# Scalar-engine share of the one-hot marks: distances and marks scheduled two lookup jobs ahead of the tensor engine

A Trainium2 kernel in raw Bass, reviewed for correctness before it was run.

## The reference

~~~python
import numpy as np
import jax
import jax.numpy as jnp
def _softmax(x, axis=-1):
    return jax.nn.softmax(x, axis=axis)
def _gelu(x):
    return jax.nn.gelu(x, approximate=True)
def _silu(x):
    return jax.nn.silu(x)
def _sigmoid(x):
    return jax.nn.sigmoid(x)
def _layernorm(x, axis=-1, eps=1e-05):
    m = jnp.mean(x, axis=axis, keepdims=True)
    v = jnp.var(x, axis=axis, keepdims=True)
    return (x - m) / jnp.sqrt(v + eps)
def _scatter_add(tgt, idx, src, axis=0):
    return tgt.at[idx].add(src)
def _segment_sum(src, seg, n):
    return jax.ops.segment_sum(src, seg, n)
kernel_name = 'mk_dlrm_tower_d1_rec_r8_637d7f'
def setup_inputs(seed: int=0):
    np.random.seed(seed)
    _w = jnp.asarray
    def _rec_inputs():
        import jax
        import jax.numpy as jnp
        _tk = jax.random.key(seed)
        dense_ctx = jax.random.normal(jax.random.fold_in(_tk, 190), (512, 16), jnp.float32)
        ids = jnp.stack([jax.random.randint(jax.random.fold_in(_tk, 200 + f), (512,), 0, v, jnp.int32) for f, v in enumerate([1250, 1000, 1000, 1250, 12500, 12500, 1250, 125000, 1000, 12500, 1250, 1250, 1000, 1250, 12500, 1000, 12500, 1000, 1000, 1250, 1250, 12500, 1000, 1000, 1250, 1000, 12500])], axis=1)
        tbl_0 = 0.05 * jax.random.normal(jax.random.fold_in(_tk, 500 + 0), (1250, 128), jnp.float32)
        tbl_1 = 0.05 * jax.random.normal(jax.random.fold_in(_tk, 500 + 1), (1000, 128), jnp.float32)
        tbl_2 = 0.05 * jax.random.normal(jax.random.fold_in(_tk, 500 + 2), (1000, 128), jnp.float32)
        tbl_3 = 0.05 * jax.random.normal(jax.random.fold_in(_tk, 500 + 3), (1250, 128), jnp.float32)
        tbl_4 = 0.05 * jax.random.normal(jax.random.fold_in(_tk, 500 + 4), (12500, 128), jnp.float32)
        tbl_5 = 0.05 * jax.random.normal(jax.random.fold_in(_tk, 500 + 5), (12500, 128), jnp.float32)
        tbl_6 = 0.05 * jax.random.normal(jax.random.fold_in(_tk, 500 + 6), (1250, 128), jnp.float32)
        tbl_7 = 0.05 * jax.random.normal(jax.random.fold_in(_tk, 500 + 7), (125000, 128), jnp.float32)
        tbl_8 = 0.05 * jax.random.normal(jax.random.fold_in(_tk, 500 + 8), (1000, 128), jnp.float32)
        tbl_9 = 0.05 * jax.random.normal(jax.random.fold_in(_tk, 500 + 9), (12500, 128), jnp.float32)
        tbl_10 = 0.05 * jax.random.normal(jax.random.fold_in(_tk, 500 + 10), (1250, 128), jnp.float32)
        tbl_11 = 0.05 * jax.random.normal(jax.random.fold_in(_tk, 500 + 11), (1250, 128), jnp.float32)
        tbl_12 = 0.05 * jax.random.normal(jax.random.fold_in(_tk, 500 + 12), (1000, 128), jnp.float32)
        tbl_13 = 0.05 * jax.random.normal(jax.random.fold_in(_tk, 500 + 13), (1250, 128), jnp.float32)
        tbl_14 = 0.05 * jax.random.normal(jax.random.fold_in(_tk, 500 + 14), (12500, 128), jnp.float32)
        tbl_15 = 0.05 * jax.random.normal(jax.random.fold_in(_tk, 500 + 15), (1000, 128), jnp.float32)
        tbl_16 = 0.05 * jax.random.normal(jax.random.fold_in(_tk, 500 + 16), (12500, 128), jnp.float32)
        tbl_17 = 0.05 * jax.random.normal(jax.random.fold_in(_tk, 500 + 17), (1000, 128), jnp.float32)
        tbl_18 = 0.05 * jax.random.normal(jax.random.fold_in(_tk, 500 + 18), (1000, 128), jnp.float32)
        tbl_19 = 0.05 * jax.random.normal(jax.random.fold_in(_tk, 500 + 19), (1250, 128), jnp.float32)
        tbl_20 = 0.05 * jax.random.normal(jax.random.fold_in(_tk, 500 + 20), (1250, 128), jnp.float32)
        tbl_21 = 0.05 * jax.random.normal(jax.random.fold_in(_tk, 500 + 21), (12500, 128), jnp.float32)
        tbl_22 = 0.05 * jax.random.normal(jax.random.fold_in(_tk, 500 + 22), (1000, 128), jnp.float32)
        tbl_23 = 0.05 * jax.random.normal(jax.random.fold_in(_tk, 500 + 23), (1000, 128), jnp.float32)
        tbl_24 = 0.05 * jax.random.normal(jax.random.fold_in(_tk, 500 + 24), (1250, 128), jnp.float32)
        tbl_25 = 0.05 * jax.random.normal(jax.random.fold_in(_tk, 500 + 25), (1000, 128), jnp.float32)
        tbl_26 = 0.05 * jax.random.normal(jax.random.fold_in(_tk, 500 + 26), (12500, 128), jnp.float32)
        _rk = jax.random.fold_in(_tk, 7)
        W_top1 = 0.0521996 * jax.random.normal(jax.random.fold_in(_tk, 801), (367, 512), jnp.float32)
        W_top2 = 0.0441942 * jax.random.normal(jax.random.fold_in(_tk, 802), (512, 256), jnp.float32)
        W_top3 = 0.0625 * jax.random.normal(jax.random.fold_in(_tk, 803), (256, 1), jnp.float32)
        b_top1 = jnp.zeros((512,), jnp.float32)
        b_top2 = jnp.zeros((256,), jnp.float32)
        return (dense_ctx, ids, tbl_0, tbl_1, tbl_2, tbl_3, tbl_4, tbl_5, tbl_6, tbl_7, tbl_8, tbl_9, tbl_10, tbl_11, tbl_12, tbl_13, tbl_14, tbl_15, tbl_16, tbl_17, tbl_18, tbl_19, tbl_20, tbl_21, tbl_22, tbl_23, tbl_24, tbl_25, tbl_26, W_top1, b_top1, W_top2, b_top2, W_top3)
    dense_ctx, ids, tbl_0, tbl_1, tbl_2, tbl_3, tbl_4, tbl_5, tbl_6, tbl_7, tbl_8, tbl_9, tbl_10, tbl_11, tbl_12, tbl_13, tbl_14, tbl_15, tbl_16, tbl_17, tbl_18, tbl_19, tbl_20, tbl_21, tbl_22, tbl_23, tbl_24, tbl_25, tbl_26, W_top1, b_top1, W_top2, b_top2, W_top3 = _rec_inputs()
    def _L0_rec_setup():
        import jax, jax.numpy as jnp
        import numpy as np
        key = jax.random.key(seed)
        B, F, D = (2048, 27, 128)
        inputs = jax.random.normal(key, (B, F, D), dtype=jnp.float32)
        return {'inputs': inputs, 'num_feas': F}
    _L0_rec_all = _L0_rec_setup()
    _L0_rec_in = {k: v for k, v in _L0_rec_all.items() if k in ()}
    del _L0_rec_all
    return {'dense_ctx': dense_ctx, 'ids': ids, 'tbl_0': tbl_0, 'tbl_1': tbl_1, 'tbl_2': tbl_2, 'tbl_3': tbl_3, 'tbl_4': tbl_4, 'tbl_5': tbl_5, 'tbl_6': tbl_6, 'tbl_7': tbl_7, 'tbl_8': tbl_8, 'tbl_9': tbl_9, 'tbl_10': tbl_10, 'tbl_11': tbl_11, 'tbl_12': tbl_12, 'tbl_13': tbl_13, 'tbl_14': tbl_14, 'tbl_15': tbl_15, 'tbl_16': tbl_16, 'tbl_17': tbl_17, 'tbl_18': tbl_18, 'tbl_19': tbl_19, 'tbl_20': tbl_20, 'tbl_21': tbl_21, 'tbl_22': tbl_22, 'tbl_23': tbl_23, 'tbl_24': tbl_24, 'tbl_25': tbl_25, 'tbl_26': tbl_26, 'W_top1': W_top1, 'b_top1': b_top1, 'W_top2': W_top2, 'b_top2': b_top2, 'W_top3': W_top3}
def reference(dense_ctx, ids, tbl_0, tbl_1, tbl_2, tbl_3, tbl_4, tbl_5, tbl_6, tbl_7, tbl_8, tbl_9, tbl_10, tbl_11, tbl_12, tbl_13, tbl_14, tbl_15, tbl_16, tbl_17, tbl_18, tbl_19, tbl_20, tbl_21, tbl_22, tbl_23, tbl_24, tbl_25, tbl_26, W_top1, b_top1, W_top2, b_top2, W_top3):
    import jax
    import jax.numpy as jnp
    def _L0_rec_ref(inputs, num_feas):
        import jax, jax.numpy as jnp
        import numpy as np
        dot_products = jnp.einsum('bnd,bmd->bnm', inputs, inputs)
        r, c = np.tril_indices(num_feas, k=-1)
        flat_interactions = dot_products[:, c, r]
        return flat_interactions
    e = jnp.stack([tbl_0[ids[:, 0]], tbl_1[ids[:, 1]], tbl_2[ids[:, 2]], tbl_3[ids[:, 3]], tbl_4[ids[:, 4]], tbl_5[ids[:, 5]], tbl_6[ids[:, 6]], tbl_7[ids[:, 7]], tbl_8[ids[:, 8]], tbl_9[ids[:, 9]], tbl_10[ids[:, 10]], tbl_11[ids[:, 11]], tbl_12[ids[:, 12]], tbl_13[ids[:, 13]], tbl_14[ids[:, 14]], tbl_15[ids[:, 15]], tbl_16[ids[:, 16]], tbl_17[ids[:, 17]], tbl_18[ids[:, 18]], tbl_19[ids[:, 19]], tbl_20[ids[:, 20]], tbl_21[ids[:, 21]], tbl_22[ids[:, 22]], tbl_23[ids[:, 23]], tbl_24[ids[:, 24]], tbl_25[ids[:, 25]], tbl_26[ids[:, 26]]], axis=1)
    z = _L0_rec_ref(e, 27)
    z = z.reshape(z.shape[0], -1)
    h = jnp.concatenate([z, dense_ctx], axis=1)
    h = jnp.maximum(h @ W_top1 + b_top1, 0.0)
    h = jnp.maximum(h @ W_top2 + b_top2, 0.0)
    y = h @ W_top3
    return y
_drawn_inputs = setup_inputs
def setup_inputs(seed=0):
    import zlib
    import numpy as np
    out = dict(_drawn_inputs(seed))
    spreads = {'b_top1': (0.0, 0.1), 'b_top2': (0.0, 0.1)}
    factors = {}
    for name, (base, spread) in spreads.items():
        noise = np.random.default_rng([zlib.crc32(name.encode()), seed]).standard_normal(out[name].shape)
        drawn = base * np.exp(spread * noise) if base else spread * noise
        out[name] = jnp.asarray(drawn.astype(out[name].dtype))
    for name, factor in factors.items():
        out[name] = (out[name] * factor).astype(out[name].dtype)
    return out
~~~

## The kernel before

This version passed the check below.

~~~python
from contextlib import ExitStack
import concourse.bass as bass
from concourse import mybir
F32 = mybir.dt.float32
F32R = mybir.dt.float32r
I32 = mybir.dt.int32
ALU = mybir.AluOpType
ACT = mybir.ActivationFunctionType
B, F, D = 512, 27, 128
DENSE, H1, H2 = 16, 512, 256
P = 128
STRIP = 32
BANK = 512
M1, M2 = H1 // P, H2 // P
TILES = [(b, P) for b in range(0, B, P)]
TP = 125
TP_EVEN = TP // 16 * 16
FOUND = [(1, 0, 8), (2, 0, 8), (8, 0, 8), (12, 0, 8), (15, 0, 8), (17, 0, 8),
         (18, 128, 8), (22, 128, 8), (23, 128, 8), (25, 128, 8), (0, 128, 10), (3, 128, 10)]
JOBS = [(s0, B - s0) for _, s0, _ in FOUND]
CHUNKS = [c for _, _, c in FOUND]
MOST = max(CHUNKS)
NEEDED = [len([1 for s0, _ in JOBS if s0 <= b0]) for b0, _ in TILES]
MARK_SIZE = 1024
def chunks(n):
    return 1 << (MARK_SIZE // n).bit_length() - 1
UNITS = [(j, c, c + chunks(n)) for j, (_, n) in enumerate(JOBS) for c in range(0, CHUNKS[j], chunks(n))]
def units_of(j):
    return [u for u in UNITS if u[0] == j]
HALF = [units_of(j)[(len(units_of(j)) + 1) // 2][1] for j in range(len(JOBS))]
def chunks_in(j, h):
    return (0, HALF[j]) if h == 0 else (HALF[j], CHUNKS[j])
def units_in(j, h):
    return [u for u in units_of(j) if (u[1] >= HALF[j]) == bool(h)]
HELPED = 12
BY_ACT = [u for u in UNITS if u[0] < HELPED and u[2] == CHUNKS[u[0]]]
BY_DVE = [u for u in UNITS if u not in BY_ACT]
MB = 8
MARK_BUFS, RAW_BUFS, SPLIT_BUFS, ROW_BUFS = MB, 3, 3, 2
def through(units, j):
    return len([u for u in units if u[0] <= j])
def highs(j, h):
    return h + 1 if j == 0 else j + 2
PLACES = [f for f in range(F) if f not in [x for x, _, _ in FOUND]] + [f for f, _, _ in FOUND[::-1]]
def place_of(j):
    return F - 1 - j
N_GATHERED = [F - n for n in NEEDED]
SLOTS = max(N_GATHERED)
AT_ID = [sum(N_GATHERED[:i]) for i in range(len(TILES))]
PER_BANK = BANK // P
F_PITCH = -(-F // PER_BANK) * PER_BANK
GROUPS = [[range(g, min(g + PER_BANK, ng)) for g in range(0, ng, PER_BANK)] for ng in N_GATHERED]
RING_BANKS = 3
K_STEPS = (F - 1) // 2
PAIRS = F * K_STEPS
BLOCKS = -(-(PAIRS + DENSE) // P)
PAIRS_IN = [min(P, PAIRS - c * P) for c in range(BLOCKS)]
K_IN = [min(P, PAIRS + DENSE - c * P) for c in range(BLOCKS)]
DENSE_AT = PAIRS_IN[-1]
PART_BLOCKS = [[0], list(range(1, BLOCKS))]
EARLY = P // K_STEPS + 1
MIDDLE = EARLY + (F - EARLY) // 2
WARM_FIRST = 8
WARM_SECOND = 6
GRAM_PARTS = 4
def steps():
    turns = [[("turn", i, g) for g in range(len(GROUPS[i]))] for i in range(len(TILES))]
    halves = [("find", j, h) for j in range(NEEDED[0], len(JOBS)) for h in range(2)]
    def gram(i, between):
        out = []
        for q in range(GRAM_PARTS):
            out += [("gram", i, q)] + between[q]
        return out
    def l1(i):
        return [("l1", i, m) for m in range(M1)]
    def l2(i):
        return [("l2", i, m) for m in range(M2)]
    order = []
    for j in range(NEEDED[0]):
        order += [("find", j, 0), ("find", j, 1)] + turns[0][j:j + 1]
    order += turns[0][NEEDED[0]:]
    h, t = halves, turns[1]
    order += gram(0, [h[0:1], h[1:2], h[2:3], h[3:4]])
    order += t[0:1] + h[4:6] + [("pairs", 0, 0), ("pairs", 0, 1)] + t[1:2] + l1(0) + h[6:8] + t[2:3] + h[8:10] + t[3:4]
    order += h[10:]
    t = turns[2]
    order += gram(1, [[("l2", 0, 0)], [("l2", 0, 1)], [], t[0:1]])
    order += [("l3", 0)] + t[1:2] + [("pairs", 1, 0), ("pairs", 1, 1)] + l1(1) + t[2:3] + l2(1) + t[3:] + [("l3", 1)]
    t = turns[3]
    order += gram(2, [[], t[0:1], [], t[1:2]])
    order += [("pairs", 2, 0), ("pairs", 2, 1)] + l1(2) + t[2:3] + l2(2) + [("l3", 2)] + t[3:]
    order += gram(3, [[], [], [], []])
    order += [("pairs", 3, 0), ("pairs", 3, 1)] + l1(3) + l2(3) + [("l3", 3)]
    return order
STEPS = steps()
RING = [s for s in STEPS if s[0] != "gram" and s[:1] + s[2:] != ("find", 1)]
FIRST_RING = len([s for s in STEPS[:STEPS.index(("gram", 0, 0))] if s in RING])
MOVED = [s for s in RING if s[0] in ("find", "turn")]
TURNS = [s for s in STEPS if s[0] == "turn"]
LAST_OF = [max(e for e, s in enumerate(MOVED)
               if (s[1] == i if s[0] == "turn" else JOBS[s[1]][0] <= TILES[i][0])) for i in range(len(TILES))]
def marks_order():
    made, used, before = 0, 0, []
    for s in STEPS:
        n = min(len(UNITS), used + MARK_BUFS)
        before.append(UNITS[made:n])
        made = max(made, n)
        if s[0] == "find":
            used += len(units_in(s[1], s[2]))
    return before
def build(nc, ids, found_ids, tables, w1, w2, small, denseT, out):
    ctx = ExitStack()
    with ctx:
        def sb(name, shape, dt=F32):
            return ctx.enter_context(nc.sbuf_tensor(name, shape, dt))
        def pb(name, shape):
            return ctx.enter_context(nc.psum_tensor(name, shape, F32))
        def sem(name):
            return ctx.enter_context(nc.semaphore(name))
        ids_sb = sb("ids_sb", [P, sum(N_GATHERED)], I32)
        rows = sb("rows", [P, ROW_BUFS, SLOTS, D])
        rowsT = sb("rowsT", [P, B, F_PITCH])
        rowsT_f = rowsT[:, :, :].rearrange("p b f -> p f b")
        raw = sb("raw", [TP, RAW_BUFS, MOST * D])
        high = sb("high", [TP, SPLIT_BUFS, MOST * D], F32R)
        low = sb("low", [TP, SPLIT_BUFS, MOST * D], F32R)
        fids = sb("fids", [len(FOUND), B], I32)
        fids_r = sb("fids_r", [P, B], F32R)
        pick = sb("pick", [P, len(FOUND), P], F32R)
        row_no_i = {c: sb(f"row_no_i{c}", [P, c], I32) for c in sorted(set(CHUNKS))}
        row_no = {c: sb(f"row_no{c}", [P, c]) for c in sorted(set(CHUNKS))}
        away = sb("away", [TP, MARK_SIZE])
        marks = sb("marks", [TP, MARK_BUFS, MARK_SIZE], F32R)
        gram = sb("gram", [P, F + K_STEPS, STRIP])
        pairs = sb("pairs", [P, F, K_STEPS])
        pairs_flat = pairs[:, :, :].rearrange("p a k -> p (a k)")
        zT = sb("zT", [P, BLOCKS, B])
        w1_sb = sb("w1_sb", [P, BLOCKS, H1])
        w2_sb = sb("w2_sb", [P, M1, H2])
        small_sb = sb("small_sb", [P, M1 + M2 + M2])
        b1_sb, b2_sb, w3_sb = small_sb[:, 0:M1], small_sb[:, M1:M1 + M2], small_sb[:, M1 + M2:]
        h1T = sb("h1T", [P, M1, P])
        h2T = sb("h2T", [P, M2, P])
        y_sb = sb("y_sb", [1, B])
        ident = sb("ident", [P, P])
        ring = pb("ring", [P, RING_BANKS, BANK])
        ids_ps = pb("ids_ps", [P, 2, BANK])
        ids_too = pb("ids_too", [P, BANK])
        gram_ps = pb("gram_ps", [P, STRIP, STRIP])
        ids_in = sem("ids_in")
        fids_in = sem("fids_in")
        first_half_in = [sem(f"first_half_in{h}") for h in range(2)]
        raw_in = [sem(f"raw_in{r}") for r in range(RAW_BUFS)]
        w1_in = sem("w1_in")
        w2_in = sem("w2_in")
        small_in = sem("small_in")
        dense_in = sem("dense_in")
        ident_zero = sem("ident_zero")
        ident_ready = sem("ident_ready")
        row_no_made = sem("row_no_made")
        row_no_ready = sem("row_no_ready")
        gram_cleared = sem("gram_cleared")
        pick_ready = sem("pick_ready")
        fids_cleared = sem("fids_cleared")
        fids_ready = sem("fids_ready")
        row_in = [[sem(f"row_in{r}_{s}") for s in range(SLOTS)] for r in range(ROW_BUFS)]
        high_ready = sem("high_ready")
        low_ready = sem("low_ready")
        spread = sem("spread")
        spread_too = sem("spread_too")
        marked = sem("marked")
        marked_too = sem("marked_too")
        away_ready = sem("away_ready")
        marks_used = sem("marks_used")
        turned = sem("turned")
        taken = sem("taken")
        products = sem("products")
        regrouped = sem("regrouped")
        repeated = sem("repeated")
        early_ready = sem("early_ready")
        middle_ready = sem("middle_ready")
        late_ready = sem("late_ready")
        paired = sem("paired")
        z_ready = sem("z_ready")
        l1_done = sem("l1_done")
        h1_ready = sem("h1_ready")
        l2_done = sem("l2_done")
        h2_ready = sem("h2_ready")
        l3_done = sem("l3_done")
        y_ready = sem("y_ready")
        out_done = sem("out_done")
        def ring_bank(step):
            if step[0] == "find":
                step = step[:2] + (0,)
            e = RING.index(step)
            if e >= FIRST_RING:
                return ring[:, e % RING_BANKS, :]
            at = e % (RING_BANKS + 2)
            if at < RING_BANKS:
                return ring[:, at, :]
            at = (at - RING_BANKS) * STRIP // 2
            return gram_ps[:, at:at + STRIP // 2, :].rearrange("p g j -> p (g j)")
        def mark_of(unit, c):
            n = JOBS[unit[0]][1]
            return marks[:, UNITS.index(unit) % MARK_BUFS, (c - unit[1]) * n:(c - unit[1] + 1) * n]
        def marks_of(unit):
            j, c0, c1 = unit
            return marks[:, UNITS.index(unit) % MARK_BUFS, 0:(c1 - c0) * JOBS[j][1]].rearrange(
                "p (c b) -> p c b", c=c1 - c0)
        def window(n, a0, a1):
            flat = gram[0:n, :, :].rearrange("p j i -> p (j i)")
            start = flat[:, (a0 + 1) * STRIP + a0:]
            return bass.AP(start.tensor, start.offset,
                           [list(start.ap[0]), [STRIP + 1, a1 - a0], [STRIP, K_STEPS]])
        block = ctx.enter_context(nc.Block())
        @block.sync
        def _(sp):
            sp.dma_start(ids_sb[:, :], ids).then_inc(ids_in, 16)
            sp.dma_start(fids[:, :], found_ids).then_inc(fids_in, 16)
            for k, (f, _, c) in enumerate(FOUND):
                if k >= RAW_BUFS:
                    sp.wait_ge(low_ready, 2 * (k - RAW_BUFS + 1))
                whole = tables[f].rearrange("(p r) d -> p (r d)", r=c)
                if k == 0:
                    for h in range(2):
                        d0, d1 = (x * D for x in chunks_in(k, h))
                        for p0, p1 in ((0, TP_EVEN), (TP_EVEN, TP)):
                            sp.dma_start(raw[p0:p1, k, d0:d1], whole[p0:p1, d0:d1]).then_inc(first_half_in[h], 16)
                else:
                    for p0, p1 in ((0, TP_EVEN), (TP_EVEN, TP)):
                        sp.dma_start(raw[p0:p1, k % RAW_BUFS, 0:c * D],
                                     whole[p0:p1, :]).then_inc(raw_in[k % RAW_BUFS], 16)
                if k == 1:
                    sp.dma_start(small_sb[:, :], small).then_inc(small_in, 16)
                if k == 4:
                    sp.dma_start(zT[DENSE_AT:DENSE_AT + DENSE, BLOCKS - 1, :], denseT).then_inc(dense_in, 16)
                if 4 <= k < 4 + BLOCKS:
                    c = k - 4
                    whole_16 = K_IN[c] // 16 * 16
                    for p0, p1 in ((0, whole_16), (whole_16, K_IN[c])):
                        if p1 > p0:
                            sp.dma_start(w1_sb[p0:p1, c, :], w1[c * P + p0:c * P + p1, :]).then_inc(w1_in, 16)
                if k == 4 + BLOCKS:
                    sp.dma_start(w2_sb[:, :, :], w2.rearrange("(m p) n -> p m n", p=P)).then_inc(w2_in, 16)
            sp.wait_ge(y_ready, len(TILES))
            sp.dma_start(out, y_sb[:, :]).then_inc(out_done, 16)
            sp.wait_ge(out_done, 16)
        @block.gpsimd
        def _(pool):
            nc.gpsimd.memset(ident[:, :], 0.0).then_inc(ident_zero, 1)
            pool.wait_ge(ident_zero, 1)
            nc.gpsimd.affine_select(out=ident[:, :], in_=ident[:, :], compare_op=ALU.not_equal, fill=1.0,
                                    base=0, pattern=[[-1, P]], channel_multiplier=1).then_inc(ident_ready, 1)
            for c in row_no_i:
                nc.gpsimd.iota(row_no_i[c][:, :], pattern=[[1, c]], base=0,
                               channel_multiplier=c).then_inc(row_no_made, 1)
            for i, (_, n) in enumerate(TILES):
                if i == 0:
                    pool.wait_ge(ids_in, 16)
                for s in range(N_GATHERED[i]):
                    if i >= ROW_BUFS and s % PER_BANK == 0:
                        pool.wait_ge(turned, TURNS.index(("turn", i - ROW_BUFS, s // PER_BANK)) + 1)
                    nc.gpsimd.indirect_dma_start(
                        out=rows[0:n, i % ROW_BUFS, s, :], out_offset=None, in_=tables[PLACES[s]],
                        in_offset=bass.IndirectOffsetOnAxis(ap=ids_sb[0:n, AT_ID[i] + s:AT_ID[i] + s + 1], axis=0),
                    ).then_inc(row_in[i % ROW_BUFS][s], 16)
        @block.tensor
        def _(pe):
            def use_ring(step):
                at = RING.index(step)
                held = [s for s in RING[:at] if ring_bank(s) == ring_bank(step)]
                if held:
                    kind, i, *part = held[-1]
                    if kind == "pairs":
                        pe.wait_ge(z_ready, 2 * i + part[0] + 1)
                    elif kind == "l1":
                        pe.wait_ge(h1_ready, M1 * i + part[0] + 1)
                    elif kind == "l2":
                        pe.wait_ge(h2_ready, M2 * i + part[0] + 1)
                    elif kind == "l3":
                        pe.wait_ge(y_ready, i + 1)
                    else:
                        pe.wait_ge(taken, MOVED.index(held[-1]) + 1)
                return ring_bank(step)
            def spread_ids(j):
                b0, n = JOBS[j]
                if j >= 2:
                    pe.wait_ge(marked, through(BY_DVE, j - 2))
                nc.tensor.matmul(ids_ps[:, j % 2, 0:n], pick[:, j, :], fids_r[:, b0:b0 + n],
                                 start=True, stop=True).then_inc(spread, 1)
            def spread_ids_too(j):
                b0, n = JOBS[j]
                if j >= 1:
                    pe.wait_ge(away_ready, j)
                nc.tensor.matmul(ids_too[:, 0:n], pick[:, j, :], fids_r[:, b0:b0 + n],
                                 start=True, stop=True).then_inc(spread_too, 1)
            def warm(times, bank):
                for _ in range(times):
                    nc.tensor.matmul(bank[:, 0:P], ident[:, :], ident[:, :], start=True, stop=True)
            pe.wait_ge(ident_ready, 1)
            warm(WARM_FIRST, ring[:, 0, :])
            pe.wait_ge(fids_ready, 1)
            pe.wait_ge(pick_ready, 1)
            spread_ids(0)
            spread_ids_too(0)
            spread_ids(1)
            warm(WARM_SECOND, ring[:, 0, :])
            pe.wait_ge(gram_cleared, 1)
            for step in STEPS:
                kind, i = step[:2]
                if kind == "find":
                    _, n = JOBS[i]
                    half = step[2]
                    bank = use_ring(step) if half == 0 else ring_bank(step)
                    pe.wait_ge(low_ready, 2 * i + half + 1)
                    for unit in units_in(i, half):
                        _, c0, c1 = unit
                        if c1 == CHUNKS[i] and i + 2 < len(JOBS):
                            spread_ids(i + 2)
                        if c1 == CHUNKS[i] and i + 1 < HELPED:
                            spread_ids_too(i + 1)
                        if unit in BY_ACT:
                            pe.wait_ge(marked_too, BY_ACT.index(unit) + 1)
                        else:
                            pe.wait_ge(marked, BY_DVE.index(unit) + 1)
                        for c in range(c0, c1):
                            for part in (high, low):
                                last = nc.tensor.matmul(
                                    bank[:, 0:n], part[:, i % SPLIT_BUFS, c * D:(c + 1) * D], mark_of(unit, c),
                                    start=c == 0 and part is high, stop=c == CHUNKS[i] - 1 and part is low)
                        last.then_inc(marks_used, 1)
                elif kind == "turn":
                    n = TILES[i][1]
                    bank = use_ring(step)
                    for m, s in enumerate(GROUPS[i][step[2]]):
                        pe.wait_ge(row_in[i % ROW_BUFS][s], 16 * (i // ROW_BUFS + 1))
                        last = nc.tensor.transpose(bank[:, m * n:(m + 1) * n],
                                                   rows[0:n, i % ROW_BUFS, s, :], ident[0:n, 0:n])
                    last.then_inc(turned, 1)
                elif kind == "gram":
                    b0, n = TILES[i]
                    part = step[2]
                    if part == 0:
                        pe.wait_ge(taken, LAST_OF[i] + 1)
                        if i >= 1:
                            pe.wait_ge(regrouped, 2 * i)
                    for g in range(part * STRIP // GRAM_PARTS, (part + 1) * STRIP // GRAM_PARTS):
                        for s in range(n // STRIP):
                            places = rowsT[:, b0 + s * STRIP + g, 0:F]
                            last = nc.tensor.matmul(gram_ps[s * STRIP:s * STRIP + F, g, 0:F], places, places,
                                                    start=True, stop=True)
                    if part == GRAM_PARTS - 1:
                        last.then_inc(products, 1)
                elif kind == "pairs":
                    n = TILES[i][1]
                    bank = use_ring(step)
                    if step[2] == 0:
                        pe.wait_ge(early_ready, i + 1)
                    else:
                        pe.wait_ge(middle_ready, i + 1)
                        pe.wait_ge(late_ready, i + 1)
                    for c in PART_BLOCKS[step[2]]:
                        last = nc.tensor.transpose(bank[0:PAIRS_IN[c], c * P:c * P + n],
                                                   pairs_flat[0:n, c * P:c * P + PAIRS_IN[c]],
                                                   ident[0:n, 0:n])
                    last.then_inc(paired, 1)
                elif kind == "l1":
                    b0, n = TILES[i]
                    m = step[2]
                    if i == 0 and m == 0:
                        pe.wait_ge(w1_in, 16 * (BLOCKS + 1))
                        pe.wait_ge(dense_in, 16)
                    bank = use_ring(step)
                    for c in range(BLOCKS):
                        if m == 0 and c < 2:
                            pe.wait_ge(z_ready, 2 * i + c + 1)
                        last = nc.tensor.matmul(bank[:, 0:n],
                                                w1_sb[0:K_IN[c], c, m * P:(m + 1) * P],
                                                zT[0:K_IN[c], c, b0:b0 + n],
                                                start=c == 0, stop=c == BLOCKS - 1)
                    last.then_inc(l1_done, 1)
                elif kind == "l2":
                    n = TILES[i][1]
                    m = step[2]
                    if i == 0 and m == 0:
                        pe.wait_ge(w2_in, 16)
                    bank = use_ring(step)
                    for c in range(M1):
                        if m == 0:
                            pe.wait_ge(h1_ready, M1 * i + c + 1)
                        last = nc.tensor.matmul(bank[:, 0:n],
                                                w2_sb[:, c, m * P:(m + 1) * P], h1T[:, c, 0:n],
                                                start=c == 0, stop=c == M1 - 1)
                    last.then_inc(l2_done, 1)
                elif kind == "l3":
                    n = TILES[i][1]
                    bank = use_ring(step)
                    for c in range(M2):
                        pe.wait_ge(h2_ready, M2 * i + c + 1)
                        last = nc.tensor.matmul(bank[0:1, 0:n], w3_sb[:, c:c + 1], h2T[:, c, 0:n],
                                                start=c == 0, stop=c == M2 - 1)
                    last.then_inc(l3_done, 1)
        @block.vector
        def _(dve):
            nc.vector.memset(gram_ps[:, :, :], 0.0).then_inc(gram_cleared, 1)
            nc.vector.memset(fids_r[:, :].bitcast(F32), 0.0).then_inc(fids_cleared, 1)
            dve.wait_ge(ident_ready, 1)
            nc.vector.tensor_copy(pick[:, :, :], ident[:, 0:len(FOUND)].rearrange("p (k o) -> p k o", o=1)
                                  .to_broadcast([P, len(FOUND), P])).then_inc(pick_ready, 1)
            dve.wait_ge(row_no_made, len(row_no))
            for c in row_no:
                nc.vector.tensor_copy(row_no[c][:, :], row_no_i[c][:, :]).then_inc(row_no_ready, 1)
            dve.wait_ge(fids_cleared, 1)
            dve.wait_ge(fids_in, 16)
            nc.vector.tensor_copy(fids_r[0:len(FOUND), :], fids[:, :]).then_inc(fids_ready, 1)
            dve.wait_ge(row_no_ready, len(row_no))
            def subtract(j, h):
                dve.wait_ge(high_ready, highs(j, h))
                d0, d1 = (x * D for x in chunks_in(j, h))
                nc.vector.tensor_tensor(low[:, j % SPLIT_BUFS, d0:d1], raw[:, j % RAW_BUFS, d0:d1],
                                        high[:, j % SPLIT_BUFS, d0:d1].bitcast(F32),
                                        ALU.subtract).then_inc(low_ready, 1)
            def mark(unit):
                j, c0, c1 = unit
                n = JOBS[j][1]
                u = UNITS.index(unit)
                if c0 == 0:
                    dve.wait_ge(spread, j + 1)
                if u >= MARK_BUFS:
                    dve.wait_ge(marks_used, u - MARK_BUFS + 1)
                which = row_no[CHUNKS[j]][0:TP, c0:c1].rearrange("p (c o) -> p c o", o=1)
                index = ids_ps[0:TP, j % 2, 0:n].rearrange("p (o b) -> p o b", o=1)
                nc.vector.tensor_tensor(marks_of(unit), index.to_broadcast([TP, c1 - c0, n]),
                                        which.to_broadcast([TP, c1 - c0, n]), ALU.is_equal).then_inc(marked, 1)
                if c0 in (0, HALF[j]):
                    subtract(j, int(c0 != 0))
            for step, units in zip(STEPS, marks_order()):
                kind, i, *more = step
                for unit in units:
                    if unit in BY_DVE:
                        mark(unit)
                if kind == "gram" and more[0] == GRAM_PARTS - 1:
                    n = TILES[i][1]
                    dve.wait_ge(products, i + 1)
                    if i >= 1:
                        dve.wait_ge(late_ready, i)
                        dve.wait_ge(paired, 2 * i)
                    for j0, j1 in ((0, K_STEPS), (K_STEPS, F)):
                        nc.vector.transpose(gram[0:n, j0:j1, :], gram_ps[0:n, :, j0:j1].rearrange("p s j -> p j s"),
                                            ).then_inc(regrouped, 1)
                    dve.wait_ge(regrouped, 2 * i + 2)
                    nc.vector.tensor_copy(pairs[0:n, 0:EARLY, :], window(n, 0, EARLY)).then_inc(early_ready, 1)
                    dve.wait_ge(repeated, i + 1)
                    nc.vector.tensor_copy(pairs[0:n, EARLY:MIDDLE, :],
                                          window(n, EARLY, MIDDLE)).then_inc(middle_ready, 1)
                elif kind == "pairs":
                    b0, n = TILES[i]
                    dve.wait_ge(paired, 2 * i + more[0] + 1)
                    for c in PART_BLOCKS[more[0]]:
                        last = nc.vector.tensor_copy(zT[0:PAIRS_IN[c], c, b0:b0 + n],
                                                     ring_bank(step)[0:PAIRS_IN[c], c * P:c * P + n])
                    last.then_inc(z_ready, 1)
        @block.scalar
        def _(act):
            def split(k):
                if k >= RAW_BUFS:
                    act.wait_ge(raw_in[k % RAW_BUFS], 32 * (k // RAW_BUFS + (k % RAW_BUFS > 0)))
                else:
                    act.wait_ge(raw_in[k], 32)
                if k >= SPLIT_BUFS:
                    act.wait_ge(marks_used, through(UNITS, k - SPLIT_BUFS))
                nc.scalar.copy(high[:, k % SPLIT_BUFS, 0:CHUNKS[k] * D],
                               raw[:, k % RAW_BUFS, 0:CHUNKS[k] * D]).then_inc(high_ready, 1)
            def distances(unit):
                j, c0, c1 = unit
                n = JOBS[j][1]
                if j == 0:
                    act.wait_ge(row_no_ready, len(row_no))
                act.wait_ge(spread_too, j + 1)
                if j >= 1:
                    act.wait_ge(marked_too, j)
                for c in range(c0, c1):
                    last = nc.scalar.activation(away[:, (c - c0) * n:(c - c0 + 1) * n], ids_too[0:TP, 0:n],
                                                ACT.Abs, bias=row_no[CHUNKS[j]][0:TP, c:c + 1], scale=-1.0)
                last.then_inc(away_ready, 1)
            def mark(unit):
                j, c0, c1 = unit
                n = JOBS[j][1]
                u = UNITS.index(unit)
                act.wait_ge(away_ready, j + 1)
                if u >= MARK_BUFS:
                    act.wait_ge(marks_used, u - MARK_BUFS + 1)
                nc.scalar.activation(marks[:, u % MARK_BUFS, 0:(c1 - c0) * n], away[:, 0:(c1 - c0) * n], ACT.Relu,
                                     bias=1.0, scale=-1.0).then_inc(marked_too, 1)
            for h in range(2):
                act.wait_ge(first_half_in[h], 32)
                d0, d1 = (x * D for x in chunks_in(0, h))
                nc.scalar.copy(high[:, 0, d0:d1], raw[:, 0, d0:d1]).then_inc(high_ready, 1)
            turns = 0
            for step, units in zip(STEPS, marks_order()):
                kind, i = step[:2]
                for unit in units:
                    if unit[1] == 0 and unit[0] + 1 < SPLIT_BUFS:
                        split(unit[0] + 1)
                    if unit == BY_ACT[0]:
                        distances(unit)
                        mark(unit)
                if kind == "find" and step[2] == 1:
                    b0, n = JOBS[i]
                    if i + 1 < HELPED:
                        distances(BY_ACT[i + 1])
                        mark(BY_ACT[i + 1])
                    act.wait_ge(marks_used, through(UNITS, i))
                    nc.scalar.copy(rowsT_f[:, place_of(i), b0:b0 + n],
                                   ring_bank(step)[:, 0:n]).then_inc(taken, 1)
                    if i + SPLIT_BUFS < len(JOBS):
                        split(i + SPLIT_BUFS)
                elif kind == "turn":
                    b0, n = TILES[i]
                    group = GROUPS[i][step[2]]
                    turns += 1
                    act.wait_ge(turned, turns)
                    src = ring_bank(step)[:, 0:len(group) * n]
                    nc.scalar.copy(rowsT[:, b0:b0 + n, group[0]:group[-1] + 1],
                                   src.rearrange("p (f b) -> p b f", b=n)).then_inc(taken, 1)
                elif kind == "gram" and step[2] == GRAM_PARTS - 1:
                    n = TILES[i][1]
                    act.wait_ge(regrouped, 2 * i + 1)
                    nc.scalar.copy(gram[0:n, F:F + K_STEPS, K_STEPS:F],
                                   gram[0:n, 0:K_STEPS, K_STEPS:F]).then_inc(repeated, 1)
                    act.wait_ge(repeated, i + 1)
                    act.wait_ge(regrouped, 2 * i + 2)
                    nc.scalar.copy(pairs[0:n, MIDDLE:F, :], window(n, MIDDLE, F)).then_inc(late_ready, 1)
                elif kind == "l1":
                    n = TILES[i][1]
                    m = step[2]
                    if i == 0 and m == 0:
                        act.wait_ge(small_in, 16)
                    act.wait_ge(l1_done, M1 * i + m + 1)
                    nc.scalar.activation(h1T[:, m, 0:n], ring_bank(step)[:, 0:n], ACT.Relu,
                                         bias=b1_sb[:, m:m + 1]).then_inc(h1_ready, 1)
                elif kind == "l2":
                    n = TILES[i][1]
                    m = step[2]
                    act.wait_ge(l2_done, M2 * i + m + 1)
                    nc.scalar.activation(h2T[:, m, 0:n], ring_bank(step)[:, 0:n], ACT.Relu,
                                         bias=b2_sb[:, m:m + 1]).then_inc(h2_ready, 1)
                elif kind == "l3":
                    b0, n = TILES[i]
                    act.wait_ge(l3_done, i + 1)
                    nc.scalar.copy(y_sb[0:1, b0:b0 + n], ring_bank(step)[0:1, 0:n]).then_inc(y_ready, 1)
def kernel(**inputs):
    import concourse.bacc as bacc
    import numpy as np
    from concourse.bass_utils import run_bass_kernel_spmd
    order = []
    for a in range(F):
        for k in range(1, K_STEPS + 1):
            low, high = sorted((PLACES[a], PLACES[(a + k) % F]))
            order.append(high * (high - 1) // 2 + low)
    order += range(PAIRS, PAIRS + DENSE)
    ids = np.asarray(inputs["ids"])
    w1 = np.asarray(inputs["W_top1"])
    b1, b2, w3 = (np.asarray(inputs[n]) for n in ("b_top1", "b_top2", "W_top3"))
    arrays = {
        "ids": np.concatenate([ids[b0:b0 + n, PLACES[:ng]] for (b0, n), ng in zip(TILES, N_GATHERED)], axis=1),
        "found_ids": np.ascontiguousarray(ids[:, [f for f, _, _ in FOUND]].T),
        **{f"tbl_{f}": np.asarray(inputs[f"tbl_{f}"]) for f in range(F)},
        "w1": np.ascontiguousarray(w1[order]),
        "w2": np.asarray(inputs["W_top2"]),
        "small": np.concatenate([x.reshape(-1, P).T for x in (b1, b2, w3)], axis=1),
        "denseT": np.ascontiguousarray(np.asarray(inputs["dense_ctx"]).T),
    }
    nc = bacc.Bacc("TRN2", target_bir_lowering=False, num_devices=1)
    at = {n: nc.dram_tensor(n, a.shape, mybir.dt.from_np(a.dtype), kind="ExternalInput").ap()
          for n, a in arrays.items()}
    out = nc.dram_tensor("y", (1, B), F32, kind="ExternalOutput").ap()
    build(nc, at["ids"], at["found_ids"], [at[f"tbl_{f}"] for f in range(F)],
          at["w1"], at["w2"], at["small"], at["denseT"], out)
    result = run_bass_kernel_spmd(nc, [arrays], core_ids=[0])
    return result.results[0]["y"].reshape(B, 1)
~~~

## The change

The last mark unit of every lookup job is built on the scalar engine from `ids_too`, and the version before built it only one job ahead of its use. This version moves the chain `spread_ids_too` → `distances` → `mark` one job earlier. The first two jobs are prepared at the start, and each `find` step then prepares job `i + 2`. The distances come before the copy out of the ring bank and the mark after it, so the tensor engine should find the marks already waiting.

~~~diff
--- before.py
+++ after.py
@@ -304,8 +304,9 @@
             spread_ids(0)
             spread_ids_too(0)
             spread_ids(1)
             warm(WARM_SECOND, ring[:, 0, :])
+            spread_ids_too(1)
             pe.wait_ge(gram_cleared, 1)
             for step in STEPS:
                 kind, i = step[:2]
                 if kind == "find":
@@ -316,10 +317,10 @@
                     for unit in units_in(i, half):
                         _, c0, c1 = unit
                         if c1 == CHUNKS[i] and i + 2 < len(JOBS):
                             spread_ids(i + 2)
-                        if c1 == CHUNKS[i] and i + 1 < HELPED:
-                            spread_ids_too(i + 1)
+                        if c1 == CHUNKS[i] and i + 2 < HELPED:
+                            spread_ids_too(i + 2)
                         if unit in BY_ACT:
                             pe.wait_ge(marked_too, BY_ACT.index(unit) + 1)
                         else:
                             pe.wait_ge(marked, BY_DVE.index(unit) + 1)
@@ -501,19 +502,20 @@
                 kind, i = step[:2]
                 for unit in units:
                     if unit[1] == 0 and unit[0] + 1 < SPLIT_BUFS:
                         split(unit[0] + 1)
-                    if unit == BY_ACT[0]:
+                    if unit in BY_ACT[:2]:
                         distances(unit)
                         mark(unit)
                 if kind == "find" and step[2] == 1:
                     b0, n = JOBS[i]
-                    if i + 1 < HELPED:
-                        distances(BY_ACT[i + 1])
-                        mark(BY_ACT[i + 1])
+                    if i + 2 < HELPED:
+                        distances(BY_ACT[i + 2])
                     act.wait_ge(marks_used, through(UNITS, i))
                     nc.scalar.copy(rowsT_f[:, place_of(i), b0:b0 + n],
                                    ring_bank(step)[:, 0:n]).then_inc(taken, 1)
+                    if i + 2 < HELPED:
+                        mark(BY_ACT[i + 2])
                     if i + SPLIT_BUFS < len(JOBS):
                         split(i + SPLIT_BUFS)
                 elif kind == "turn":
                     b0, n = TILES[i]
~~~

## The check

The check is the build for the chip, then a run in the instruction-level simulator with its race detector on. The run must end, and the outputs must be finite and agree with the reference within bounds. The ways it can end:

A. it passes
B. a data race: two accesses to the same memory (SBUF, PSUM or DRAM) that nothing orders, a PSUM bank conflict among them
C. a semaphore race: a wait that different increments can meet, or an increment or clear that is not ordered with a wait and can change what the wait sees
D. deadlock or hang: instructions wait on each other for ever, whether the build finds the cycle, the simulator stops, or the run times out
E. NaN or inf turns up in an output or on the way
F. wrong values: finite, but they differ from the reference by more than the check allows
G. a read of memory that was never written or still holds another tile's data, or an access out of bounds
H. the build refuses the kernel: no space, an operand or instruction that the hardware rules do not allow, or a check of the builder such as low-precision accumulation
I. the chip stops the program with an error

## The review, before the run

The change touches the `ids_too` bank, the `away` buffer, the `marks` slots, and the semaphores `spread_too`, `away_ready`, `marked_too` and `marks_used`.

**`ids_too` (PE writes, ACT reads).** `spread_ids_too(j)` waits `away_ready >= j`, so `distances(j-1)` has finished reading. `distances(j)` waits `spread_too >= j + 1`. The calls now run 0 and 1 at the start, then `i + 2` for i = 0..9, which makes 12 increments in job order. The early `spread_ids_too(1)` needs only `distances(0)`. That needs DMA data, `row_no_ready` and `spread_too >= 1`, so the start cannot lock.

**`away` (one buffer).** `distances(j)` waits `marked_too >= j`, and `mark(j)` waits `away_ready >= j + 1`. ACT issues D0 M0 D1 M1, then D2, copy, M2, and so on. No overwrite is possible.

**`marks` slots.** The reuse guard `act.wait_ge(marks_used, u - MARK_BUFS + 1)` is unchanged, and PE still waits `marked_too`. There is no race. Values, shapes and dtypes are unchanged.

**When the guard can be met.** This place deserves the least trust. `mark(BY_ACT[i + 2])` now sits in ACT's `("find", i, 1)` step. By then ACT has waited only for `marks_used >= through(UNITS, i)`.

- Both n = 512 and n = 384 give two chunks per unit. Jobs 0–9 (8 chunks) therefore have 4 units each, and jobs 10 and 11 (10 chunks) have 5.
- For a target job j ≤ 9, the last unit is u = 4j + 3 and the guard is 4j − 4 = 4(j − 1). That equals `through(UNITS, j - 2)`, so it is exactly met.
- For job 10, the last unit `(10, 8, 10)` has u = 44 and the guard is 37. At `("find", 8, 1)` only 36 units are through. The 37th is `(9, 0, 2)`, which PE uses in `("find", 9, 0)`.
- For job 11, u = 49 and the guard is 42. At `("find", 9, 1)` only 40 are through, so it has the same defect.

The question is whether PE can reach `("find", 9, 0)` while ACT stands in `mark` of job 10. `steps()` puts this between `h[4:6]` and `h[6:8]`: `pairs 0 0`, `pairs 0 1`, `turn 1 1`, `l1 0 0` to `l1 0 3`. The ring entries, with bank e % 3, are:

| Step | e | bank |
|---|---|---|
| find 8 | 15 | 0 |
| pairs 0 0 | 16 | 1 |
| pairs 0 1 | 17 | 2 |
| turn 1 1 | 18 | 0 |
| l1 0 0 | 19 | 1 |
| l1 0 1 | 20 | 2 |
| l1 0 2 | 21 | 0 |
| l1 0 3 | 22 | 1 |
| find 9 | 23 | 2 |

PE gets through both pairs steps, because `late_ready` was given earlier. It passes `turn 1 1`, because find 8 was copied before the mark. It passes `l1 0 0` and `l1 0 1`, which need `z_ready` from DVE and `w1_in` and `dense_in` from DMAs that SP issues without needing this `mark`.

For `l1 0 2`, `use_ring` finds bank 0 held by `turn 1 1` and waits `taken >= 17`. ACT has made 16. The 17th is the copy in ACT's `("turn", 1, 1)` step, which lies behind the blocked `mark`. The Trainium skill's "Trainium Architecture — The Big Picture" page says each engine runs its own instruction stream and synchronises only through semaphores, so ACT cannot skip ahead.

The cycle is closed: ACT waits `marks_used >= 37` from PE's find 9, and PE waits `taken >= 17` from ACT. DVE cannot break it, since neither semaphore is its own. Find 9 also needs `h1_ready >= 2`, which is behind the same ACT wait.

In the version before, `mark` of job 10 stood in `("find", 9, 1)`. PE could already have used unit 36 there without any later ACT work, so the same guard was harmless.

The earlier trips (jobs 0–9) show no race or wrong value that would be reported first. Nothing changes in operand rules or memory sizes.

Chances: A 3, B 2, C 1, D 92, E 0.5, F 0.5, G 0.5, H 0.5, I 0.

Forecast: D

## The result

The version deadlocked.

~~~text
DeadlockException: Deadlock detected!
simulate(): machine quiescent with 30 timeline(s) still parked — deadlock:
  core 0 I-1656: parked on SemWait { wait: SyncWait { sync_type: semaphore, id: 163, ant_name: Some("spread"), wait_mode: sem_ge_imm, wait_value: Some(12), wait_reg: None }, receive_overhead_ns: 11 }
  core 0 I-1855: parked on SemWait { wait: SyncWait { sync_type: semaphore, id: 168, ant_name: Some("marks_used"), wait_mode: sem_ge_imm, wait_value: Some(37), wait_reg: None }, receive_overhead_ns: 8 }
  core 0 I-1857: parked on DeviceAcquire { device: Engine { engine: Activation, component: WAIT_STAGE }, role: OTHER, parts: DeviceParts { mask: 65535, mode: 0 } }
  core 0 I-294: parked on SemWait { wait: SyncWait { sync_type: semaphore, id: 169, ant_name: Some("turned"), wait_mode: sem_ge_imm, wait_value: Some(9), wait_reg: None }, receive_overhead_ns: 8 }
  core 0 I-794: parked on DeviceAcquire { device: Engine { engine: PE, component: WAIT_STAGE }, role: OTHER, parts: DeviceParts { mask: 65535, mode: 0 } }
  core 0 I-794: parked on SemWait { wait: SyncWait { sync_type: semaphore, id: 170, ant_name: Some("taken"), wait_mode: sem_ge_imm, wait_value: Some(17), wait_reg: None }, receive_overhead_ns: 29 }
  core 0 I-795: parked on DeviceAcquire { device: Engine { engine: PE, component: WAIT_STAGE }, role: OTHER, parts: DeviceParts { mask: 65535, mode: 0 } }
  core 0 I-796: parked on DeviceAcquire { device: Engine { engine: PE, component: WAIT_STAGE }, role: OTHER, parts: DeviceParts { mask: 65535, mode: 0 } }
  core 0 I-798: parked on DeviceAcquire { device: Engine { engine: PE, component: WAIT_STAGE }, role: OTHER, parts: DeviceParts { mask: 65535, mode: 0 } }
  core 0 I-799: parked on DeviceAcquire { device: Engine { engine: PE, component: WAIT_STAGE }, role: OTHER, parts: DeviceParts { mask: 65535, mode: 0 } }
  core 0 I-800: parked on DeviceAcquire { device: Engine { engine: PE, component: WAIT_STAGE }, role: OTHER, parts: DeviceParts { mask: 65535, mode: 0 } }
  core 0 I-803: parked on DeviceAcquire { device: Engine { engine: PE, component: WAIT_STAGE }, role: OTHER, parts: DeviceParts { mask: 65535, mode: 0 } }
  core 0 I-97: parked on SemWait { wait: SyncWait { sync_type: semaphore, id: 184, ant_name: Some("y_ready"), wait_mode: sem_ge_imm, wait_value: Some(4), wait_reg: None }, receive_overhead_ns: 0 }
  Core 0: ACT waits for PE, PE waits for ACT.
[cut]
~~~

## The repair

A later version passed the same check. Against the failing version:

~~~diff
--- before.py
+++ after.py
@@ -305,7 +305,6 @@
             spread_ids_too(0)
             spread_ids(1)
             warm(WARM_SECOND, ring[:, 0, :])
-            spread_ids_too(1)
             pe.wait_ge(gram_cleared, 1)
             for step in STEPS:
                 kind, i = step[:2]
@@ -318,8 +317,8 @@
                         _, c0, c1 = unit
                         if c1 == CHUNKS[i] and i + 2 < len(JOBS):
                             spread_ids(i + 2)
-                        if c1 == CHUNKS[i] and i + 2 < HELPED:
-                            spread_ids_too(i + 2)
+                        if c0 == 0 and i + 1 < HELPED:
+                            spread_ids_too(i + 1)
                         if unit in BY_ACT:
                             pe.wait_ge(marked_too, BY_ACT.index(unit) + 1)
                         else:
@@ -503,18 +502,17 @@
                 for unit in units:
                     if unit[1] == 0 and unit[0] + 1 < SPLIT_BUFS:
                         split(unit[0] + 1)
-                    if unit in BY_ACT[:2]:
+                    if unit == BY_ACT[0]:
                         distances(unit)
                         mark(unit)
-                if kind == "find" and step[2] == 1:
+                if kind == "find" and step[2] == 0 and i + 1 < HELPED:
+                    distances(BY_ACT[i + 1])
+                    mark(BY_ACT[i + 1])
+                elif kind == "find" and step[2] == 1:
                     b0, n = JOBS[i]
-                    if i + 2 < HELPED:
-                        distances(BY_ACT[i + 2])
                     act.wait_ge(marks_used, through(UNITS, i))
                     nc.scalar.copy(rowsT_f[:, place_of(i), b0:b0 + n],
                                    ring_bank(step)[:, 0:n]).then_inc(taken, 1)
-                    if i + 2 < HELPED:
-                        mark(BY_ACT[i + 2])
                     if i + SPLIT_BUFS < len(JOBS):
                         split(i + SPLIT_BUFS)
                 elif kind == "turn":
~~~

## Which parts matter

Each of these was run through the same check:

- only the part of the repair at lines 321 to 322 (from `if c1 == CHUNKS[i] and i + 2 < HELPED:`) of the failing version: failed with a data race ("PsumBankConflict: PSUM bank conflict (core 0): Activation READ(ids_too) and the earlier PE WRITE(ids_too) both use PSUM bank 5, partitions 0-31, and nothing orders them: the earlier instruction is PE instruction #19 and engine Activation is only synchronized with PE instructions through #18. Two engines may not access one 2048-byte PSUM bank within the same 32-partition quadrant at the same time, reads included and whether or not their bytes overlap (here partitions 0-127 on PE and 0-124 on Activation): the bank is one single-ported RAM per partition and")
- the repair without its part at lines 308 to 308 (from `spread_ids_too(1)`) of the failing version: failed with a data race ("PsumBankConflict: PSUM bank conflict (core 0): Activation READ(ids_too) and the earlier PE WRITE(ids_too) both use PSUM bank 5, partitions 0-31, and nothing orders them: the earlier instruction is PE instruction #19 and engine Activation is only synchronized with PE instructions through #18. Two engines may not access one 2048-byte PSUM bank within the same 32-partition quadrant at the same time, reads included and whether or not their bytes overlap (here partitions 0-127 on PE and 0-124 on Activation): the bank is one single-ported RAM per partition and")
- only the part of the repair at lines 308 to 308 (from `spread_ids_too(1)`) of the failing version: deadlocked, as before
- only the part of the repair at lines 506 to 512 (from `if unit in BY_ACT[:2]:`) of the failing version: deadlocked, as before
- only the part of the repair at lines 516 to 517 (from `if i + 2 < HELPED:`) of the failing version: deadlocked, as before
- the repair without its part at lines 321 to 322 (from `if c1 == CHUNKS[i] and i + 2 < HELPED:`) of the failing version: deadlocked, as before

## Why

**The cause.** The change moves `mark(BY_ACT[i + 2])` into the scalar engine's `("find", i, 1)` step, after the copy. The guard inside it, `act.wait_ge(marks_used, u - MARK_BUFS + 1)`, was not changed.

**The arithmetic.** `chunks(512)` and `chunks(384)` are both 2. Jobs 0–9 therefore have 4 units each, and jobs 10 and 11 have 5. For a last unit u = 4j + 3 with j ≤ 9, the guard is 4(j − 1), which is `through(UNITS, j - 2)`. The wait before the copy already covers it. Job 10's last unit is u = 44, so its guard is 37. At `("find", 8, 1)` only `through(UNITS, 8)` = 36 are covered. The 37th increment comes from unit 36, `(9, 0, 2)`.

**The order.** From `steps()`, both engines follow this sequence: find 8, pairs 0 0, pairs 0 1, turn 1 1, l1 0 0 to l1 0 3, find 9.

- ACT stands in its find 8 step, in `mark` of job 10. It waits for `marks_used` 37, which PE gives only in find 9.
- PE has gone on to l1 0 2, ring entry 21, bank 0. The last holder of that bank is turn 1 1, entry 18, which is number 16 in `MOVED`. PE waits for `taken` 17.
- That increment is ACT's copy in its turn 1 1 step, after the blocked `mark`.

The tool prints both of these waits, `marks_used` at 37 and `taken` at 17, and "ACT waits for PE, PE waits for ACT."

The other semaphore waits printed are victims. `spread` 12 comes from `spread_ids(11)` in PE's find 9. `turned` 9 is turn 1 2, which comes after find 9. `y_ready` 4 comes at the end.

**The repair.** The ACT lines remove this cycle. Lines 511 to 512 and 516 to 517, which worked two jobs ahead, go. `distances` and `mark` for job i + 1 now stand in `("find", i, 0)`. Job 10's guard of 37 is then met at `("find", 9, 0)`, after ACT has done turn 1 1 and all four l1 steps. PE can use unit 36 without any later work from ACT. This cures the fault: the wait stays, and what it needs is now reachable.

The PE lines, 308 and 321 to 322, did not cause the cycle, but the ACT move needs them to match it:

- The repair without 308 failed with a bank conflict on `ids_too`. `spread_ids_too(1)` is then issued twice, and the second waits only for `away_ready` 1 while `distances(1)` may be reading. Lines 321 to 322 alone fail with the same message.
- The repair without 321 to 322 deadlocked. By the code, PE's first in-loop call is `spread_ids_too(2)`, which waits for `away_ready` 2. `distances(1)` waits for `spread_too` 2, which has reached only 1.

The other three parts, each alone, deadlocked. Their waits are not printed, and by the code all three stop before find 8, in waits other than those two. With 506 to 512 alone, `mark` of job 2 precedes its own `distances`. With 516 to 517 alone, job 2's mark is never made. With 308 alone, the missing spread of job 1 holds ACT in `distances(1)`, and PE then waits for `away_ready` 2.

**Not settled.** The repair without 506 to 512, or without 516 to 517, was not run. Neither was a version that keeps the two-job lead and moves only job 10's mark later.

## On a chip

A chip would hang too: the two waits form a cycle fixed by the program order of two engines, whatever the timing. This rests on the code and on the Trainium skill's "Debugging Trainium Hangs" page, which lists an unsatisfiable set of semaphore waits as a cause of hangs. No run on a chip is shown.

## The review in hindsight

The forecast was right, and both wait values it derived, 37 and 17, are those the tool printed. The deciding step was to work out the guard for every job instead of stopping at jobs 0–9, where it is "exactly met", and then to walk PE's ring banks from find 8 to find 9 until one of them needed ACT work that stands behind the mark.

One statement is wrong: for job 11 the review says "At `("find", 9, 1)` only 40 are through, so it has the same defect." The guard of 42 does exceed 40, but the same bank walk closes no cycle there. After find 9, PE meets turn 1 2 (entry 24, bank 0, last held by l1 0 2) and find 10 (entry 25, bank 1, last held by l1 0 3). For their banks both need only `h1_ready`, which ACT gave before find 9. Units 40 and 41 are marked by DVE, and job 10's high parts were split at `("find", 7, 1)`. PE could therefore bring `marks_used` to 42 (not run). A guard above the covered count is a suspicion, and only the walk between the two steps makes it a deadlock.

## What to carry to other kernels

When a producer is moved earlier in one engine's order, recompute its buffer-reuse wait for every trip, above all the trips whose unit count differs from the rest. Where the wait needs a later step of another engine, walk that engine's path to that step and look for any wait on work that now stands behind the moved one. Move the paired waits and calls on the other engine together: here, repairs with one PE part missing failed with a bank conflict or a deadlock.
